# Start-up loads and expert-group order: first patch tile and convolution weights loaded in halves, QKV weights moved to the ScalarE DMA queue, PE and ScalarE group steps reordered

A Trainium2 kernel in raw Bass, reviewed for correctness before it was run.

## The reference

~~~python
import numpy as np
import jax
import jax.numpy as jnp
def _softmax(x, axis=-1):
    return jax.nn.softmax(x, axis=axis)
def _gelu(x):
    return jax.nn.gelu(x, approximate=True)
def _silu(x):
    return jax.nn.silu(x)
def _sigmoid(x):
    return jax.nn.sigmoid(x)
def _layernorm(x, axis=-1, eps=1e-05):
    m = jnp.mean(x, axis=axis, keepdims=True)
    v = jnp.var(x, axis=axis, keepdims=True)
    return (x - m) / jnp.sqrt(v + eps)
def _scatter_add(tgt, idx, src, axis=0):
    return tgt.at[idx].add(src)
def _segment_sum(src, seg, n):
    return jax.ops.segment_sum(src, seg, n)
kernel_name = 'mk_vit_tower_d1_tok_img768_r4_48a25b'
def setup_inputs(seed: int=0):
    np.random.seed(seed)
    _w = jnp.asarray
    def _rec_inputs():
        import jax
        import jax.numpy as jnp
        _rk = jax.random.key(seed)
        x = -0.000222058 + 0.999998 * jax.random.normal(jax.random.fold_in(_rk, 1), (64, 3, 96, 96), jnp.float32)
        return x
    x = _rec_inputs()
    def _L0_tok_setup():
        import jax, jax.numpy as jnp
        import numpy as np
        from jax import lax
        HIDDEN = 192
        C_IN = 3
        PATCH = 16
        SIDE = 32
        NUM_PATCHES = SIDE * SIDE
        def _position_ids(nb_h, nb_w):
            boundaries = np.arange(1.0 / SIDE, 1.0, 1.0 / SIDE, dtype=np.float32)
            frac_h = np.arange(0.0, 1.0 - 1e-06, 1.0 / nb_h, dtype=np.float32)
            frac_w = np.arange(0.0, 1.0 - 1e-06, 1.0 / nb_w, dtype=np.float32)
            bh = np.searchsorted(boundaries, frac_h, side='right')
            bw = np.searchsorted(boundaries, frac_w, side='right')
            return jnp.asarray((bh[:, None] * SIDE + bw).reshape(-1), dtype=jnp.int32)
        key = jax.random.key(seed)
        k1, k2, k3 = jax.random.split(key, 3)
        pixel_values = jax.random.normal(k1, (32, C_IN, 128, 128), dtype=jnp.float32)
        conv_w = jax.random.normal(k2, (HIDDEN, C_IN, PATCH, PATCH), dtype=jnp.float32) * 0.02
        conv_b = jnp.zeros((HIDDEN,), dtype=jnp.float32)
        pos_table = jax.random.normal(k3, (NUM_PATCHES, HIDDEN), dtype=jnp.float32) * 0.02
        return {'pixel_values': pixel_values, 'conv_w': conv_w, 'conv_b': conv_b, 'pos_table': pos_table}
    _L0_tok_all = _L0_tok_setup()
    _L0_tok_in = {k: v for k, v in _L0_tok_all.items() if k in ('conv_w', 'conv_b', 'pos_table')}
    del _L0_tok_all
    def _L0_attn_setup():
        import jax, jax.numpy as jnp
        import numpy as np
        NHEAD = 12
        EPS = 1e-05
        def layernorm_nobias(x, gamma):
            mu = jnp.mean(x, axis=-1, keepdims=True)
            var = jnp.var(x, axis=-1, keepdims=True)
            return (x - mu) * jax.lax.rsqrt(var + EPS) * gamma
        key = jax.random.key(seed)
        ks = jax.random.split(key, 10)
        b, l, d = (4, 512, 192)
        s = d ** (-0.5)
        return {'x': jax.random.normal(ks[0], (b, l, d), jnp.float32), 'Wq': jax.random.normal(ks[1], (d, d), jnp.float32) * s, 'Wk': jax.random.normal(ks[2], (d, d), jnp.float32) * s, 'bk': jax.random.normal(ks[3], (d,), jnp.float32) * 0.02, 'Wv': jax.random.normal(ks[4], (d, d), jnp.float32) * s, 'bv': jax.random.normal(ks[5], (d,), jnp.float32) * 0.02, 'gq': jnp.ones((d,), jnp.float32), 'gk': jnp.ones((d,), jnp.float32), 'Wo': jax.random.normal(ks[6], (d, d), jnp.float32) * s, 'bo': jnp.zeros((d,), jnp.float32)}
    _L0_attn_all = _L0_attn_setup()
    _L0_attn_in = {k: v for k, v in _L0_attn_all.items() if k in ('Wq', 'Wk', 'bk', 'Wv', 'bv', 'gq', 'gk', 'Wo', 'bo')}
    del _L0_attn_all
    def _L0_ffn_setup():
        import jax, jax.numpy as jnp
        import numpy as np
        D_MODEL = 192
        D_FF = 768
        N_EXPERTS = 9
        key = jax.random.key(seed)
        ks = jax.random.split(key, 7)
        scale = 0.02
        return {'x': jax.random.normal(ks[0], (2, 256, D_MODEL), jnp.float32), 'Ws': jax.random.normal(ks[1], (D_MODEL, N_EXPERTS), jnp.float32) * scale, 'bs': jnp.zeros((N_EXPERTS,), jnp.float32), 'W1': jax.random.normal(ks[2], (N_EXPERTS, D_MODEL, D_FF), jnp.float32) * scale, 'b1': jnp.zeros((N_EXPERTS, D_FF), jnp.float32), 'W2': jax.random.normal(ks[3], (N_EXPERTS, D_FF, D_MODEL), jnp.float32) * scale, 'b2': jnp.zeros((N_EXPERTS, D_MODEL), jnp.float32)}
    _L0_ffn_all = _L0_ffn_setup()
    _L0_ffn_in = {k: v for k, v in _L0_ffn_all.items() if k in ('Ws', 'bs', 'W1', 'b1', 'W2', 'b2')}
    del _L0_ffn_all
    return {'x': x, 'L0_tok_conv_w': _L0_tok_in['conv_w'], 'L0_tok_conv_b': _L0_tok_in['conv_b'], 'L0_tok_pos_table': _L0_tok_in['pos_table'], 'L0_attn_Wq': _L0_attn_in['Wq'], 'L0_attn_Wk': _L0_attn_in['Wk'], 'L0_attn_bk': _L0_attn_in['bk'], 'L0_attn_Wv': _L0_attn_in['Wv'], 'L0_attn_bv': _L0_attn_in['bv'], 'L0_attn_gq': _L0_attn_in['gq'], 'L0_attn_gk': _L0_attn_in['gk'], 'L0_attn_Wo': _L0_attn_in['Wo'], 'L0_attn_bo': _L0_attn_in['bo'], 'L0_ffn_Ws': _L0_ffn_in['Ws'], 'L0_ffn_bs': _L0_ffn_in['bs'], 'L0_ffn_W1': _L0_ffn_in['W1'], 'L0_ffn_b1': _L0_ffn_in['b1'], 'L0_ffn_W2': _L0_ffn_in['W2'], 'L0_ffn_b2': _L0_ffn_in['b2']}
def reference(x, L0_tok_conv_w, L0_tok_conv_b, L0_tok_pos_table, L0_attn_Wq, L0_attn_Wk, L0_attn_bk, L0_attn_Wv, L0_attn_bv, L0_attn_gq, L0_attn_gk, L0_attn_Wo, L0_attn_bo, L0_ffn_Ws, L0_ffn_bs, L0_ffn_W1, L0_ffn_b1, L0_ffn_W2, L0_ffn_b2):
    import jax
    import jax.numpy as jnp
    def _L0_tok_ref(pixel_values, conv_w, conv_b, pos_table):
        import jax, jax.numpy as jnp
        import numpy as np
        from jax import lax
        HIDDEN = 192
        C_IN = 3
        PATCH = 16
        SIDE = 32
        NUM_PATCHES = SIDE * SIDE
        def _position_ids(nb_h, nb_w):
            boundaries = np.arange(1.0 / SIDE, 1.0, 1.0 / SIDE, dtype=np.float32)
            frac_h = np.arange(0.0, 1.0 - 1e-06, 1.0 / nb_h, dtype=np.float32)
            frac_w = np.arange(0.0, 1.0 - 1e-06, 1.0 / nb_w, dtype=np.float32)
            bh = np.searchsorted(boundaries, frac_h, side='right')
            bw = np.searchsorted(boundaries, frac_w, side='right')
            return jnp.asarray((bh[:, None] * SIDE + bw).reshape(-1), dtype=jnp.int32)
        B, _, H, W = pixel_values.shape
        nb_h, nb_w = (H // PATCH, W // PATCH)
        patches = lax.conv_general_dilated(pixel_values, conv_w, window_strides=(PATCH, PATCH), padding='VALID', dimension_numbers=('NCHW', 'OIHW', 'NCHW'))
        patches = patches + conv_b[None, :, None, None]
        embeddings = patches.reshape(B, HIDDEN, nb_h * nb_w).transpose(0, 2, 1)
        pos_ids = _position_ids(nb_h, nb_w)
        pos_emb = pos_table[pos_ids]
        return embeddings + pos_emb[None, :, :]
    def _L0_attn_ref(x, Wq, Wk, bk, Wv, bv, gq, gk, Wo, bo):
        import jax, jax.numpy as jnp
        import numpy as np
        NHEAD = 12
        EPS = 1e-05
        def layernorm_nobias(x, gamma):
            mu = jnp.mean(x, axis=-1, keepdims=True)
            var = jnp.var(x, axis=-1, keepdims=True)
            return (x - mu) * jax.lax.rsqrt(var + EPS) * gamma
        b, l, d = x.shape
        n = NHEAD
        hd = d // n
        scale = hd ** (-0.5)
        q = layernorm_nobias(x @ Wq.T, gq)
        k = layernorm_nobias(x @ Wk.T + bk, gk)
        v = x @ Wv.T + bv
        q = q.reshape(b, l, n, hd).transpose(0, 2, 1, 3)
        k = k.reshape(b, l, n, hd).transpose(0, 2, 1, 3)
        v = v.reshape(b, l, n, hd).transpose(0, 2, 1, 3)
        scores = jnp.einsum('bnqd,bnkd->bnqk', q, k) * scale
        attn = jax.nn.softmax(scores, axis=-2)
        o = jnp.einsum('bnqk,bnkd->bnqd', attn, v)
        o = o.transpose(0, 2, 1, 3).reshape(b, l, d)
        return o @ Wo.T + bo + x
    def _L0_ffn_ref(x, Ws, bs, W1, b1, W2, b2):
        import jax, jax.numpy as jnp
        import numpy as np
        D_MODEL = 192
        D_FF = 768
        N_EXPERTS = 9
        B, S, d = x.shape
        xt = x.reshape(-1, d)
        route_prob = jax.nn.softmax(xt @ Ws + bs, axis=-1)
        p = jnp.max(route_prob, axis=-1)
        routes = jnp.argmax(route_prob, axis=-1)
        h = jax.nn.gelu(jnp.einsum('td,edf->tef', xt, W1) + b1, approximate=False)
        out = jnp.einsum('tef,efd->ted', h, W2) + b2
        common = out[:, 0, :]
        sel = jnp.take_along_axis(out, routes[:, None, None], axis=1)[:, 0, :]
        scaling = (p / jax.lax.stop_gradient(p))[:, None]
        pe = p[:, None]
        final = jnp.where((routes == 0)[:, None], common * scaling, pe * sel + (1.0 - pe) * common)
        return final.reshape(B, S, d)
    h = _L0_tok_ref(x, L0_tok_conv_w, L0_tok_conv_b, L0_tok_pos_table)
    h = h + _L0_attn_ref(_layernorm(h, axis=-1), L0_attn_Wq, L0_attn_Wk, L0_attn_bk, L0_attn_Wv, L0_attn_bv, L0_attn_gq, L0_attn_gk, L0_attn_Wo, L0_attn_bo)
    h = h + _L0_ffn_ref(_layernorm(h, axis=-1), L0_ffn_Ws, L0_ffn_bs, L0_ffn_W1, L0_ffn_b1, L0_ffn_W2, L0_ffn_b2)
    return h
_drawn_inputs = setup_inputs
def setup_inputs(seed=0):
    import zlib
    import numpy as np
    out = dict(_drawn_inputs(seed))
    spreads = {'L0_tok_conv_b': (0.0, 0.1),
     'L0_attn_gq': (1.0, 0.554),
     'L0_attn_gk': (1.0, 0.2),
     'L0_attn_bo': (0.0, 0.1),
     'L0_ffn_bs': (0.0, 0.8),
     'L0_ffn_b1': (0.0, 0.503),
     'L0_ffn_b2': (0.0, 0.1)}
    factors = {'L0_attn_bk': 8.0, 'L0_attn_bv': 3.746, 'L0_ffn_Ws': 4.257}
    for name, (base, spread) in spreads.items():
        noise = np.random.default_rng([zlib.crc32(name.encode()), seed]).standard_normal(out[name].shape)
        drawn = base * np.exp(spread * noise) if base else spread * noise
        out[name] = jnp.asarray(drawn.astype(out[name].dtype))
    for name, factor in factors.items():
        out[name] = (out[name] * factor).astype(out[name].dtype)
    return out
~~~

## The kernel before

This version passed the check below.

Parts that the change does not touch are left out, as marked.

~~~python
from contextlib import ExitStack
import concourse.bass as bass
from concourse import mybir
F32 = mybir.dt.float32
I32 = mybir.dt.int32
ALU = mybir.AluOpType
ACT = mybir.ActivationFunctionType
AX = mybir.AxisListType
P = 128
IMAGES, CHANNELS, SIDE = 64, 3, 96
PATCH = 16
GRID = SIDE // PATCH
SEQ = GRID * GRID
TOKENS = IMAGES * SEQ
TILES = TOKENS // P
D = 192
DB = D - P
PIXELS = CHANNELS * PATCH * PATCH
KC = PIXELS // P
HEADS, HD = 12, 16
HEADS_A = P // HD
TRIPLE = 3
TRIPLES = HEADS // TRIPLE
TW = TRIPLE * HD
OROWS = P - HD
CLEARED = 6
DFF = 768
FC = DFF // P
FH = DFF // 2
WCOLS = DFF + FH + FC
EXPERTS = 9
EPS = 1e-5
GROUPS = (TOKENS + (EXPERTS - 1) * (P - 1)) // P
AHEAD = 10
EARLY_ROWS = 4
ROW = D + 2
STEP_IMAGES = 2
ROW_PARTS = ((0, 2), (2, 8), (8, TILES))
STEPS = IMAGES // STEP_IMAGES
BASES_FIRST = 12
PAIR_STEPS = STEPS // 2
SPREAD_LAG, SCORE_LAG, WEIGH_LAG = 6, 7, 8
MIXER_START = TILES + 2
PATCH_END = WEIGH_LAG + PAIR_STEPS
STEP_TOKENS = STEP_IMAGES * SEQ
K3 = TRIPLE * SEQ
TE = TILES * EXPERTS
POS_TABLE_SIDE = 32
CONSTS = {}
# ... lines 50 to 55 left out
NCONST = _at
def tile_at(i, k):
    return 2 * i + k, k % 2, i + k // 2
def vit_kernel(nc, patches, conv_w, conv_b, pos, w_qkv, w_o, gq, gk, w_router, w1, w1_rest, w2, b2, consts, ids, out):
    packed = nc.dram_tensor("packed_tokens", (GROUPS * P, ROW), F32, kind="Internal").ap()
    v_dram = nc.dram_tensor("v_rows", (TOKENS, D), F32, kind="Internal").ap()
    v_by_image = v_dram.rearrange("(n k) d -> k n d", k=SEQ)
    with ExitStack() as ctx:
        def sb(name, cols, dt=F32):
            return ctx.enter_context(nc.sbuf_tensor(name, [P, cols], dt))
        def sem(name):
            return ctx.enter_context(nc.semaphore(name))
        bank = [ctx.enter_context(nc.psum_tensor(f"bank{i}", [P, 512], F32)) for i in range(4)]
        score_banks = [ctx.enter_context(nc.psum_tensor(f"score_banks{i}", [P, 2 * 512], F32)) for i in range(2)]
# ... lines 70 to 74 left out
        H = sb("H", TILES * D)
        QK = sb("QK", 4 * TOKENS)
        CST = sb("CST", NCONST)
        WO = sb("WO", 2 * D)
        WR = sb("WR", 2 * EXPERTS)
        NEGHALF = sb("NEGHALF", 2)
        LOG = sb("LOG", TE)
        KEEP1 = sb("KEEP1", TILES)
        SHARE = sb("SHARE", TILES)
        SLOT = sb("SLOT", TILES, I32)
        IDS = sb("IDS", TILES, I32)
        SLOT_ROWS = sb("SLOT_ROWS", 2 * GROUPS)
        ID = [sb(f"ID{i}", 1, I32) for i in range(2)]
        GROUP_EXPERT = sb("GROUP_EXPERT", GROUPS, I32)
        def const(name, rows=P):
            a, b = CONSTS[name]
            return CST[0:rows, a:b]
        ARENA = sb("ARENA", 5800)
        marks = [0]
# ... lines 94 to 98 left out
        PT = [cut(KC * P) for _ in range(2)]
        CW = cut(KC * D)
        WQKV = [cut(3 * D) for _ in range(2)]
        XN = [cut(D) for _ in range(2)]
        QKN = [cut(4 * P) for _ in range(2)]
        VST = [cut(D) for _ in range(2)]
        marks[0] = 0
        HT = [cut(DFF) for _ in range(2)]
        XR = [cut(D) for _ in range(2)]
        at = marks[0]
        XF = [cut(ROW) for _ in range(2)]
        YR = [cut(D) for _ in range(2)]
        cut(EARLY_ROWS * ROW - 2 * (ROW + D))
        XN2_EARLY = ARENA[:, at:at + EARLY_ROWS * ROW]
        OR = [cut(2 * P) for _ in range(2)]
        BASE = [cut(D) for _ in range(4)]
        RT = cut(8 * TE)
        RINGS = sb("RINGS", 3600)
        def ring(at, n):
            return [RINGS[:, at + i * n:at + (i + 1) * n] for i in range(2)]
        nk, ns = 2 * STEP_IMAGES * K3, STEP_IMAGES * TRIPLES * SEQ
        KR = ring(0, nk)
        SB = ring(2 * nk, ns)
        PR = ring(2 * (nk + ns), ns)
        W1R = ring(0, WCOLS)
        XTF = ring(4 * DFF, 2 * P)
        XT = [sb(f"XT{i}", 2 * P) for i in range(2)]
        V2 = [sb(f"V2{i}", STEP_IMAGES * D) for i in range(2)]
        VS = [sb(f"VS{i}", STEP_IMAGES * TRIPLES * DB) for i in range(2)]
        NP2 = STEP_IMAGES * TRIPLES
        MX = sb("MX", NP2)
        SM = sb("SM", NP2)
        RC = sb("RC", NP2)
        R2 = [sb(f"R2{i}", TRIPLE * NP2) for i in range(2)]
        GAIN = sb("GAIN", 4)
        HM = sb("HM", TRIPLE)
        PM = sb("PM", TRIPLE)
        GM = sb("GM", 2 * TRIPLE)
        STH = sb("STH", 6)
        STQK = sb("STQK", 12)
        MVH = [sb(f"MVH{i}", 2) for i in range(2)]
        MVQK = [sb(f"MVQK{i}", 4) for i in range(2)]
        RSH = [sb(f"RSH{i}", 1) for i in range(2)]
        RSQK = [sb(f"RSQK{i}", 2) for i in range(2)]
        VE = sb("VE", 3)
        CB = sb("CB", D)
        SMALL = sb("SMALL", 16 * TILES)
        SMALLE = sb("SMALLE", 8 * EXPERTS)
        GCMP = sb("GCMP", GROUPS * EXPERTS)
        QA, QB = QK[:, 0:TOKENS], QK[:, TOKENS:2 * TOKENS]
        KA, KB = QK[:, 2 * TOKENS:3 * TOKENS], QK[:, 3 * TOKENS:4 * TOKENS]
        XN2T = QK[:, 2 * TOKENS:4 * TOKENS]
        XN2_LATE = RINGS[:, 0:(TILES - EARLY_ROWS) * ROW]
        assert 2 * P * TILES == 2 * TOKENS and (TILES - EARLY_ROWS) * ROW < 4 * DFF
        COMMON = QK[:, 0:2 * TOKENS].rearrange("p (g n) -> p g n", g=2)
        def xn2_rows(t):
            if t < EARLY_ROWS:
                return XN2_EARLY[:, t * ROW:(t + 1) * ROW]
            return XN2_LATE[:, (t - EARLY_ROWS) * ROW:(t - EARLY_ROWS + 1) * ROW]
        consts_in = sem("consts_in")
        pos_in = [sem(f"pos_in{i}") for i in range(3)]
        gains_in = sem("gains_in")
        conv_w_in = sem("conv_w_in")
        qkv_w_in = sem("qkv_w_in")
        mixer_w_in = sem("mixer_w_in")
        expert_w_in = sem("expert_w_in")
        patch_in = [sem(f"patch_in{i}") for i in range(2)]
        gains_ready = sem("gains_ready")
        set_up = sem("set_up")
        cleared = sem("cleared")
        masks = sem("masks")
        h_set = sem("h_set")
        conv_done = sem("conv_done")
        h_added = sem("h_added")
        h_stats = sem("h_stats")
        h_aggr = sem("h_aggr")
        h_rstd = sem("h_rstd")
        xn_ready = sem("xn_ready")
        h_plus_xn = sem("h_plus_xn")
        xt_transposed = sem("xt_transposed")
        xt_copied = sem("xt_copied")
        qk_done = sem("qk_done")
        v_done = sem("v_done")
        v_copied = sem("v_copied")
        v_stored = [sem(f"v_stored{i}") for i in range(2)]
        qk_stats = sem("qk_stats")
        qk_aggr = sem("qk_aggr")
# ... lines 186 to 246 left out
        def stages(s, lags, counts):
            return [s - lag if 0 <= s - lag < count else None for lag, count in zip(lags, counts)]
        def two_by_two(e, step, lags, tiles, after=None, counts=None, start=0, outside=0):
            counts = counts or [tiles] * len(lags)
# ... lines 251 to 255 left out
            for s in range(start, first):
                step(0, stages(s, lags, counts))
            with e.Fori(0, (tiles - first) // 2) as i:
                for u in range(2):
                    step(i, [first + u - lag for lag in lags])
            for s in range(tiles, end):
                step(0, stages(s, lags, counts))
                if after:
                    after(s)
        def one_by_one(step, lags, tiles, after=None, counts=None, start=0):
            counts = counts or [tiles] * len(lags)
            for s in range(start, max(lag + count for lag, count in zip(lags, counts))):
                step(0, stages(s, lags, counts))
                if after and s >= tiles:
                    after(s)
        block = ctx.enter_context(nc.Block())
        @block.sync
        def _(sp):
            def h_rows(t0, t1):
                return slice(t0 * D, t1 * D)
            def load_rows(part):
                t0, t1 = ROW_PARTS[part]
                sp.dma_start(H[:, h_rows(t0, t1)], pos[:, h_rows(t0, t1)]).then_inc(pos_in[part], 16)
            sp.dma_start(PT[0], patches[0]).then_inc(patch_in[0], 16)
            sp.dma_start(CW, conv_w).then_inc(conv_w_in, 16)
            sp.dma_start(CB[:], conv_b).then_inc(pos_in[0], 16)
            load_rows(0)
            sp.dma_start(PT[1], patches[1]).then_inc(patch_in[1], 16)
            sp.dma_start(CST[:], consts).then_inc(consts_in, 16)
            for rows, n in ((slice(0, P), P), (slice(P, D + 1), DB + 1)):
                w = WQKV[rows.start // P][0:n]
                sp.dma_start(w[:, 0:D], w_qkv[rows, 0:D]).then_inc(qkv_w_in, 16)
                sp.dma_start(w[:, D:D + P], w_qkv[rows, D + DB:2 * D]).then_inc(qkv_w_in, 16)
                sp.dma_start(w[:, D + P:2 * D], w_qkv[rows, D:D + DB]).then_inc(qkv_w_in, 16)
                sp.dma_start(w[:, 2 * D:3 * D], w_qkv[rows, 2 * D:3 * D]).then_inc(qkv_w_in, 16)
            load_rows(1)
            def load_patch(t, par):
                sp.wait_ge(conv_done, t - 1)
                sp.dma_start(PT[par], patches[bass.ds(t, 1)].rearrange("a p n -> (a p) n")).then_inc(patch_in[par], 16)
            def store_v(t, par):
                sp.wait_ge(v_copied, t + 1)
                sp.dma_start(v_dram[bass.ds(t * P, P)], VST[par]).then_inc(v_stored[par], 16)
            def load_up(e):
                sp.dma_start(W1[:, bass.ds(e * WCOLS, DFF)], w1[:, bass.ds(e * DFF, DFF)]).then_inc(expert_w_in, 16)
                for g in range(2):
                    sp.dma_start(W1[g * DB:g * DB + DB, bass.ds(e * WCOLS + DFF, FH)],
                                 w1_rest[0:DB, bass.ds(e * DFF + g * FH, FH)]).then_inc(expert_w_in, 16)
            def load_down(e):
                cols = bass.ds(e * FC * D, FC * D)
                sp.dma_start(W2[:, cols], w2[:, cols]).then_inc(expert_w_in, 16)
            def v2_load(p, i, k):
                sp.wait_ge(v_stored[0], 16 * (i + (k + 2) // 2 + 1))
                sp.wait_ge(v_stored[1], 16 * (i + (k + 1) // 2 + 1))
                for par in range(2):
                    a = 2 * p + par
                    if k >= 1:
                        sp.wait_ge(vs_ready, a - 1)
                    for copy in range(TRIPLE):
                        sp.dma_start(V2[par][copy * SEQ:copy * SEQ + SEQ, :].rearrange("p (n d) -> p n d", n=STEP_IMAGES),
                                     v_by_image[:, bass.ds(a * STEP_IMAGES, STEP_IMAGES), :]).then_inc(v2_in[par], 16)
            def load_step(i, ks):
                kp, kv, k2, ke = ks
                if kp == 4:
                    load_rows(2)
                    sp.wait_ge(cleared, CLEARED)
                    for j, g in enumerate((gq, gk)):
                        for t in range(TRIPLES):
                            b, c = t % 2, t // 2
                            sp.dma_start(GAIN[b * DB:b * DB + TW, 2 * j + c:2 * j + c + 1], g[t * TW:(t + 1) * TW]).then_inc(gains_in, 16)
                if kp == 7:
                    for dst, src in (*((WO[t % 2 * DB:t % 2 * DB + TW, t // 2 * D:t // 2 * D + D], w_o[t * TW:(t + 1) * TW]) for t in range(TRIPLES)),
                                     (WO[OROWS:OROWS + 1, D:2 * D], w_o[D:D + 1]), (WR[:, 0:EXPERTS], w_router[0:P]), (WR[0:DB + 1, EXPERTS:2 * EXPERTS], w_router[P:D + 1])):
                        sp.dma_start(dst, src).then_inc(mixer_w_in, 16)
                    sp.dma_start(IDS[:], ids).then_inc(mixer_w_in, 16)
                    sp.dma_start(B1[0:EXPERTS * FC, :], w1_rest[DB:DB + 1, :].rearrange("o (n p) -> (o n) p", p=P)).then_inc(b1_in, 16)
                if kp is not None and kp >= 2:
                    t, par, half = tile_at(i, kp)
                    load_patch(t, par)
# ... lines 334 to 347 left out
            for t in range(BASES_FIRST):
                store_base(t)
            sp.wait_ge(scattered, 16 * TILES)
            for r in range(2):
                sp.dma_start(XF[r], packed[r * P:r * P + P]).then_inc(xr_in[r], 16)
            sp.dma_start(SLOT_ROWS[:, :].rearrange("p (g w) -> p g w", w=2),
                         packed.rearrange("(g p) w -> p g w", p=P)[:, :, D:ROW]).then_inc(slot_rows_in, 16)
            for t in range(BASES_FIRST, TILES):
                store_base(t)
            def load_group(i, ks):
                n, par, half = tile_at(i, ks[0])
                sp.wait_ge(ffn_t_done, n - 1)
                sp.dma_start(XF[par], packed[bass.ds(n * P, P)]).then_inc(xr_in[par], 16)
            two_by_two(sp, load_group, (0,), GROUPS, start=2)
            for ring4 in range(4):
                sp.wait_ge(out_stored[ring4], 16 * len(range(ring4, TILES, 4)))
            for par in range(2):
                sp.wait_ge(y_added[par], 16 * len(range(par, GROUPS, 2)))
        @block.tensor
        def _(pe):
            ident = const("ident")
            def conv(i, k):
                t, par, half = tile_at(i, k)
                pe.wait_ge(patch_in[par], 16 * (half + 1))
                if k >= 1:
                    pe.wait_ge(h_added, t)
                for c in range(KC):
                    last = pe.matmul(bank[0][:, 0:D], PT[par][:, c * P:c * P + P], CW[:, c * D:c * D + D],
                                     start=c == 0, stop=c == KC - 1)
                last.then_inc(conv_done, 1)
            def transpose_tile(src, dst):
                pe.transpose(dst[:, 0:P], src[:, 0:P], ident)
                return pe.transpose(dst[0:DB, P:2 * P], src[:, P:D], ident)
            def transpose_xn(i, k):
                t, par, half = tile_at(i, k)
                pe.wait_ge(xn_ready, t + 1)
                if k == 0:
                    pe.wait_ge(consts_in, 16)
                if k >= 3:
                    pe.wait_ge(qkT_copied, t - 2)
                transpose_tile(XN[par], bank[1]).then_inc(xt_transposed, 1)
            weighed, projected = [0], [0]
            def project(i, k):
                t, par, half = tile_at(i, k)
                pe.wait_ge(xt_copied, t + 1)
                if k == 0:
                    pe.wait_ge(qkv_w_in, 128)
                    pe.wait_ge(set_up, 2)
                if k >= 1:
                    pe.wait_ge(qk_normed, t)
                x = XT[par]
                pe.matmul(bank[2][:, 0:2 * D], x[:, 0:P], WQKV[0][:, 0:2 * D], start=True, stop=False)
                pe.matmul(bank[2][:, 0:2 * D], x[0:DB + 1, P:2 * P], WQKV[1][0:DB + 1, 0:2 * D], start=False, stop=True).then_inc(qk_done, 1)
                if k >= 1:
                    pe.wait_ge(v_copied, t)
                if weighed[0]:
                    pe.wait_ge(o_copied, weighed[0])
                pe.matmul(bank[3][:, 0:D], x[:, 0:P], WQKV[0][:, 2 * D:3 * D], start=True, stop=False)
                pe.matmul(bank[3][:, 0:D], x[0:DB + 1, P:2 * P], WQKV[1][0:DB + 1, 2 * D:3 * D], start=False, stop=True).then_inc(v_done, 1)
                projected[0] = t + 1
            def transpose_qk(i, k):
                t, par, half = tile_at(i, k)
                pe.wait_ge(qk_normed, t + 1)
                pe.wait_ge(xt_copied, min(t + 3, TILES) if isinstance(t, int) else t + 3)
                for j in range(4):
                    last = pe.transpose(bank[1][:, j * P:j * P + P], QKN[par][:, j * P:j * P + P], ident)
                last.then_inc(qkT_done, 1)
            def scores(p, par, k):
# ... lines 416 to 419 left out
                for c in range(2):
                    for n in range(STEP_IMAGES):
                        m, to = c * STEP_IMAGES + n, (n * 2 + c) * SEQ
                        for b in range(2):
                            rows = slice(b * DB, b * DB + TW)
                            queries = QK[rows, c * TOKENS + a * STEP_TOKENS + n * SEQ:c * TOKENS + a * STEP_TOKENS + (n + 1) * SEQ]
                            last = pe.matmul(score_banks[par][0:K3, b * 512 + to:b * 512 + to + SEQ],
                                             KR[par][rows, m * K3:(m + 1) * K3], queries, start=True, stop=True)
                last.then_inc(scores_done, 1)
            def weigh_v(p, par):
# ... lines 430 to 435 left out
                for c in range(2):
                    for n in range(STEP_IMAGES):
                        for b in range(2):
                            at = (n * TRIPLES + 2 * c + b) * DB
                            m = b * 2 * STEP_IMAGES + n * 2 + c
                            col = D + c * STEP_TOKENS + n * SEQ
                            last = pe.matmul(bank[3][b * DB:b * DB + DB, col:col + SEQ], VS[par][0:K3, at:at + DB],
                                             PR[par][0:K3, m * SEQ:(m + 1) * SEQ], start=True, stop=True)
                last.then_inc(pv_done, 1)
            def patch_step(i, ks):
# ... lines 446 to 458 left out
                if kx is not None:
                    transpose_xn(i, kx)
                if k_weigh is not None and k_weigh != PAIR_STEPS - 1:
                    weigh_v(tile_at(i, k_weigh)[0], 1)
            def project_o(i, k):
# ... lines 464 to 471 left out
                o = OR[par]
                pe.matmul(bank[0][:, 0:D], o[0:OROWS, 0:P], WO[0:OROWS, 0:D], start=True, stop=False)
                pe.matmul(bank[0][:, 0:D], o[0:OROWS + 1, P:2 * P], WO[0:OROWS + 1, D:2 * D], start=False, stop=True).then_inc(w_done, 1)
            def ffn_up(n, x, w, guard):
                for c in range(FC):
                    g, at = c // (FC // 2), c % (FC // 2) * P
                    if guard and at == 0:
                        pe.wait_ge(gelu_done, 2 * n - 1 + g)
                    pe.matmul(bank[3 + g][:, at:at + P], w[:, c * P:c * P + P], x[:, 0:P],
                              start=at == 0, stop=False, skip_group_check=True)
                for c in range(FC // 2):
                    at = c * P
                    for g in range(2):
                        rows = slice(g * DB, g * DB + DB)
                        last = pe.matmul(bank[3 + g][:, at:at + P], w[rows, DFF + at:DFF + at + P], x[rows, P:2 * P],
                                         start=False, stop=True, skip_group_check=True)
                        if c == FC // 2 - 1:
                            last.then_inc(f1_done, 1)
# ... lines 490 to 498 left out
            def route(t, par, guard):
                if guard:
                    pe.wait_ge(log_copied, t)
                else:
                    pe.wait_ge(qk_normed, TILES)
                x = XT[par]
                pe.matmul(bank[2][:, 0:EXPERTS], x[:, 0:P], WR[:, 0:EXPERTS], start=True, stop=False)
                pe.matmul(bank[2][:, 0:EXPERTS], x[0:DB + 1, P:2 * P], WR[0:DB + 1, EXPERTS:2 * EXPERTS],
                          start=False, stop=True).then_inc(router_done, 1)
            def transpose_group(i, k):
                n, par, half = tile_at(i, k)
# ... lines 510 to 513 left out
            def mixer_step(i, ks):
# ... lines 515 to 536 left out
                if k1 is not None:
                    t, par, half = tile_at(i, k1)
                    pe.wait_ge(xn2_ready, t + 1)
                    if k1 >= 1:
                        pe.wait_ge(xn2t_saved, t)
                    else:
                        pe.wait_ge(qkT_copied, TILES)
                    transpose_tile(XR[par], bank[1]).then_inc(xt1_done, 1)
            def count_ranks(s):
                if s == TILES + 1:
                    pe.wait_ge(chosen, 1)
                    onehot = RT[:, 0:TE]
                    pe.wait_ge(h2_added, TILES)
                    pe.matmul(bank[0][:, 0:TE], const("before"), onehot, start=True, stop=True)
                    pe.matmul(bank[2][:, 0:TE], const("ones"), onehot, start=True, stop=True).then_inc(ranks_done, 1)
            mixer_lags = (0, 1, 2, AHEAD, AHEAD + 1)
            def mixer_beside(s):
                if s == TILES:
                    pe.wait_ge(b1_in, 16)
                    pe.wait_ge(h_added, TILES)
                    pe.transpose(bank[0][:, 0:EXPERTS * FC], B1[0:EXPERTS * FC, :],
                                 ident[0:EXPERTS * FC, 0:EXPERTS * FC]).then_inc(b1_turned, 1)
                if s >= MIXER_START:
                    mixer_step(0, stages(s - MIXER_START, mixer_lags, [TILES] * 5))
                if s == PATCH_END - 1:
                    weigh_v(PAIR_STEPS - 1, 1)
            pe.sem_inc(qkT_done, 2)
            pe.wait_ge(conv_w_in, 16)
            one_by_one(patch_step, (0, 4, 2, 1, SCORE_LAG, WEIGH_LAG), TILES,
                       counts=(TILES,) * 4 + (PAIR_STEPS,) * 2, after=mixer_beside)
            one_by_one(mixer_step, mixer_lags, TILES, count_ranks, start=PATCH_END - MIXER_START)
            def group_step(i, ks):
                kt, kf, kh = ks
                if kt is not None and kt >= 2:
                    transpose_group(i, kt)
                if kf is not None:
                    n, par, half = tile_at(i, kf)
                    pe.wait_ge(w1_copied, n + 1)
                    pe.wait_ge(ffn_xt, n + 1)
                    ffn_up(TILES + n, XTF[par], W1R[par], True)
                if kh is not None:
                    n, par, half = tile_at(i, kh)
                    expert = pe.value_load(GROUP_EXPERT[0:1, bass.ds(n, 1)], min_val=0, max_val=EXPERTS - 1)
                    ffn_down(TILES + n, par, expert, True)
            pe.wait_ge(groups_ready, 1)
            two_by_two(pe, group_step, (0, 1, 2), GROUPS)
        @block.scalar
        def _(act):
            def copy_xt(dst, src):
                act.activation(dst[:, 0:P], src[:, 0:P], ACT.Copy)
                return act.activation(dst[0:DB, P:2 * P], src[0:DB, P:2 * P], ACT.Copy)
            def copy_twice(dst, src):
                act.activation(dst[:, 0:P], src[:, 0:P], ACT.Copy)
                act.activation(dst[0:DB, P:2 * P], src[0:DB, P:2 * P], ACT.Copy)
                return act.activation(dst[DB:P, P:2 * P], src[0:DB, P:2 * P], ACT.Copy)
            def exp_scores(p, par, k):
                a = 2 * p + par
                act.wait_ge(s_shifted, a + 1)
                if k >= 1:
                    act.wait_ge(pv_done, a - 1)
                act.activation(PR[par][0:K3, :], SB[par][0:K3, :], ACT.Exp, scale=HD ** -0.5).then_inc(exp_done, 1)
            def copy_o(p, par):
                a = 2 * p + par
                act.wait_ge(pv_done, a + 1)
                o = QK[0:OROWS, 0:2 * TOKENS].rearrange("p (c n) -> p c n", c=2)
                act.activation(o[:, :, bass.ds(a * STEP_TOKENS, STEP_TOKENS)],
                               bank[3][0:OROWS, D:D + 2 * STEP_TOKENS].rearrange("p (c n) -> p c n", c=2),
                               ACT.Copy).then_inc(o_copied, 1)
            def patch_step(i, ks):
                kx, kv, kq, k_exp, k_o = ks
                if k_exp is not None:
                    exp_scores(tile_at(i, k_exp)[0], 0, k_exp)
# ... lines 609 to 626 left out
                if kx is not None:
# ... lines 628 to 631 left out
                    copy_xt(XT[par], bank[1]).then_inc(xt_copied, 1)
            def gelu(n, par, w, guard):
                for g in range(2):
                    act.wait_ge(f1_done, 2 * n + 1 + g)
                    if guard and g == 0:
                        act.wait_ge(y_done, n - 1)
                    for c in range(FC // 2):
# ... lines 639 to 643 left out
            def mixer_step(i, ks):
                ko, kx, kg = ks
                if kg is not None:
                    t, par, half = tile_at(i, kg)
                    gelu(t, par, W1[:, 0:WCOLS], kg >= 2)
                if ko is not None:
                    t, par, half = tile_at(i, ko)
# ... lines 651 to 661 left out
                if kx is not None:
# ... lines 663 to 666 left out
                    if kx in (0, 2):
                        act.wait_ge(kr_ready, STEPS if kx else STEPS - 4)
                    copy_xt(XT[par], bank[1]).then_inc(xt1_copied, 1)
                    copy_twice(XN2T[:, bass.ds(t * 2 * P, 2 * P)], bank[1]).then_inc(xn2t_saved, 1)
            def exp_logits(s):
                if s == TILES + 2:
                    act.wait_ge(log_shifted, 1)
                    act.activation(RT[:, 3 * TE:4 * TE], RT[:, 2 * TE:3 * TE], ACT.Exp).then_inc(log_exp, 1)
            mixer_lags = (0, 2, AHEAD + 1)
            def mixer_beside(s):
                if s == TILES:
                    act.wait_ge(b1_turned, 1)
                    act.activation(W1[:, :].rearrange("p (e w) -> p e w", e=EXPERTS)[:, :, DFF + FH:WCOLS],
                                   bank[0][:, 0:EXPERTS * FC].rearrange("p (e c) -> p e c", e=EXPERTS),
                                   ACT.Copy).then_inc(b1_ready, 1)
                if s >= MIXER_START - 1:
                    mixer_step(0, stages(s - MIXER_START + 1, mixer_lags, [TILES] * 3))
            two_by_two(act, patch_step, (1, 2, 4, SCORE_LAG, WEIGH_LAG), TILES,
                       counts=(TILES,) * 3 + (PAIR_STEPS,) * 2, after=mixer_beside)
            two_by_two(act, mixer_step, mixer_lags, TILES, exp_logits, start=PATCH_END - MIXER_START + 1)
            def copy_group(n, par):
                act.wait_ge(ffn_t_done, n + 1)
                copy_twice(XTF[par], bank[5]).then_inc(ffn_xt, 1)
            def group_step(i, ks):
                kx, kg = ks
                if kx is not None and kx >= 2:
                    n, par, half = tile_at(i, kx)
                    act.wait_ge(f1_done, 2 * (TILES + n - 1))
                    copy_group(n, par)
                if kg is not None:
                    n, par, half = tile_at(i, kg)
                    gelu(TILES + n, par, W1R[par], True)
            for n in range(2):
                copy_group(n, n)
            two_by_two(act, group_step, (0, 1), GROUPS)
        @block.vector
        def _(dve):
            def norm(dst, src, mv, rstd):
                return dve.tensor_scalar(dst, src, mv[:, 0:1], rstd, ALU.subtract, ALU.mult)
            for par in range(2):
                dve.memset(XT[par][DB:DB + 1, P:2 * P], 1.0).then_inc(set_up, 1)
                dve.memset(QKN[par], 0.0).then_inc(cleared, 1)
                dve.memset(VS[par][:, :], 0.0).then_inc(cleared, 1)
            for t in (GAIN, WO):
                dve.memset(t[:, :], 0.0).then_inc(cleared, 1)
            dve.wait_ge(cleared, CLEARED)
            dve.wait_ge(h_set, 1)
            def attention_step(i, m, k_max, d, k_share):
                if k_share is not None:
                    p = tile_at(i, k_share)[0]
                    a = 2 * p + d
                    dve.wait_ge(exp_done, a + 1)
                    dve.reduce_sum(SM[0:K3, :], PR[d][0:K3, :].rearrange("p (m q) -> p m q", q=SEQ), axis=AX.X).then_inc(denom, 1)
                if k_max is not None:
                    b = 2 * tile_at(i, k_max)[0] + m
# ... lines 722 to 743 left out
            def patch_step(i, ks):
# ... lines 745 to 761 left out
                if kh == 4:
                    dve.wait_ge(consts_in, 16)
                    dve.wait_ge(gains_in, 128)
                    heads = const("heads_a")
                    dve.tensor_tensor(HM[:, :], heads[:, 0:TRIPLE], heads[:, DB // HD:DB // HD + TRIPLE], ALU.add).then_inc(masks, 1)
                    dve.tensor_copy(PM[0:K3, 0:2], const("parity", K3)).then_inc(masks, 1)
                    dve.reduce_sum(PM[0:K3, 2:3], const("parity", K3), axis=AX.X).then_inc(masks, 1)
# ... lines 769 to 868 left out
            def shares():
# ... lines 870 to 882 left out
                for place, t0, t1 in ((XN2_EARLY, 0, EARLY_ROWS), (XN2_LATE, EARLY_ROWS, TILES)):
                    rows = place.rearrange("p (t w) -> p t w", w=ROW)
                    dve.tensor_copy(rows[:, :, D], SHARE[:, t0:t1])
                    last = dve.tensor_copy(rows[:, :, D + 1].bitcast(I32), IDS[:, t0:t1])
                last.then_inc(rows_tagged, 1)
            def slots():
# ... lines 889 to 914 left out
            def copy_w1(n, par, guard):
                expert = dve.value_load(GROUP_EXPERT[0:1, bass.ds(n, 1)], min_val=0, max_val=EXPERTS - 1)
                if guard:
                    dve.wait_ge(gelu_done, 2 * (TILES + n - 1))
                dve.tensor_copy(W1R[par], W1[:, bass.ds(expert * WCOLS, WCOLS)]).then_inc(w1_copied, 1)
            def base(t):
                if t >= 4:
# ... lines 922 to 926 left out
            def after_routing(s):
# ... lines 928 to 932 left out
                if s >= TILES + 4:
                    saved = s - AHEAD
                    dve.wait_ge(y_used, saved)
                    first = 4 * (s - TILES - 4) if s < TILES + 8 else saved - 1
                    for t in range(first, min(first + 4, saved)):
                        base(t)
# ... lines 939 to 951 left out
            def group_step(i, ks):
                kw, kh = ks
                if kw is not None:
                    n, par, half = tile_at(i, kw)
                    copy_w1(n, par, True)
                if kh is not None:
                    n, par, half = tile_at(i, kh)
# ... lines 959 to 969 left out
        def _(pool):
# ... lines 971 to 987 left out
            def share(p, par):
                a = 2 * p + par
                pool.wait_ge(denom, 3 * a + 3)
                pool.wait_ge(v2_in[par], 16 * TRIPLE * (p + 1))
                pool.tensor_tensor(VS[par][0:K3, :].rearrange("p (m w) -> p m w", w=DB)[:, :, 0:TW].rearrange("p m (h d) -> p m h d", d=HD),
                                   V2[par][0:K3, :].rearrange("p (m h d) -> p m h d", h=TRIPLE, d=HD),
                                   R2[par][0:K3, :].rearrange("p (m h) -> p m h", h=TRIPLE).unsqueeze(3).to_broadcast([K3, NP2, TRIPLE, HD]),
# ... lines 995 to 1002 left out
            def patch_step(i, ks):
# ... lines 1004 to 1039 left out
                if k_share0 is not None:
                    share(tile_at(i, k_share0)[0], 0)
                if kh is not None and kh <= 7:
                    t = 2 * kh + 2
                    for part in (1, 2):
# ... lines 1045 to 1055 left out
            def mixer_step(i, ks):
                kh, = ks
                if kh is not None:
# ... lines 1059 to 1067 left out
                    if kh == EARLY_ROWS:
                        zero_packed()
                    rows = xn2_rows(t)[:, 0:D] if isinstance(t, int) else XN2_LATE[:, bass.ds((t - EARLY_ROWS) * ROW, D)]
                    pool.tensor_copy(rows, XR[par]).then_inc(xn2_saved, 1)
            mixer_lags = (0,)
            def mixer_beside(s):
# ... lines 1074 to 1104 left out
def _consts(np):
# ... lines 1106 to 1115 left out
    put("keep", np.tile(np.arange(TILES) > 0, EXPERTS))
# ... lines 1117 to 1121 left out
def _position_rows(np):
    edges = np.arange(1.0 / POS_TABLE_SIDE, 1.0, 1.0 / POS_TABLE_SIDE, dtype=np.float32)
    at = np.searchsorted(edges, np.arange(0.0, 1.0 - 1e-06, 1.0 / GRID, dtype=np.float32), side="right")
    return (at[:, None] * POS_TABLE_SIDE + at).reshape(-1)
def kernel(**inputs):
    import numpy as np
# ... lines 1128 to 1132 left out
    x = g["x"].reshape(IMAGES, CHANNELS, GRID, PATCH, GRID, PATCH).transpose(1, 3, 5, 0, 2, 4)
    x = x.reshape(KC, P, TILES, P).transpose(2, 1, 0, 3).reshape(TILES, P, KC * P)
    zero = np.zeros((D,), np.float32)
    w_k = with_row(g["L0_attn_Wk"].T, g["L0_attn_bk"])
    w_qkv = np.concatenate([with_row(g["L0_attn_Wq"].T, zero), w_k[:, P:D], w_k[:, 0:P],
                            with_row(g["L0_attn_Wv"].T, g["L0_attn_bv"])], axis=1)
    pos = g["L0_tok_pos_table"][_position_rows(np)]
    pos = np.tile(pos, (IMAGES, 1)).reshape(TILES, P, D).transpose(1, 0, 2).reshape(P, TILES * D)
    w1 = g["L0_ffn_W1"].transpose(1, 0, 2).reshape(D, EXPERTS * DFF)
    arrays = {
        "patches": x,
        "conv_w": g["L0_tok_conv_w"].reshape(D, KC, P).transpose(2, 1, 0).reshape(P, KC * D),
        "conv_b": np.tile(g["L0_tok_conv_b"], (P, 1)),
        "pos": pos,
        "w_qkv": w_qkv,
        "w_o": with_row(g["L0_attn_Wo"].T, g["L0_attn_bo"]),
        "gq": g["L0_attn_gq"][:, None],
# ... lines 1150 to 1154 left out
        "b2": np.tile(g["L0_ffn_b2"].reshape(1, -1), (P, 1)),
# ... lines 1156 to 1160 left out
    args = [nc.dram_tensor(k, v.shape, mybir.dt.from_np(v.dtype), kind="ExternalInput").ap() for k, v in arrays.items()]
    out = nc.dram_tensor("out", (TOKENS, D), F32, kind="ExternalOutput").ap()
# ... lines 1163 to 1166 left out
~~~

## The change

The change shortens the start of the kernel and tightens the expert loop. The first patch tile and the convolution weights each arrive in two halves, so that the PE can begin the first three of six contraction chunks before the rest has landed. The eight QKV weight loads are issued from the ScalarE queue, so they no longer hold up the issue of the loads on the sync queue. In the expert groups the PE runs `ffn_up` before the next group's transpose, and ScalarE runs `gelu` before the next `copy_group`, which puts the critical chain first.

~~~diff
--- before.py
+++ after.py
@@ -158,8 +158,9 @@
         consts_in = sem("consts_in")
         pos_in = [sem(f"pos_in{i}") for i in range(3)]
         gains_in = sem("gains_in")
         conv_w_in = sem("conv_w_in")
+        first_in = sem("first_in")
         qkv_w_in = sem("qkv_w_in")
         mixer_w_in = sem("mixer_w_in")
         expert_w_in = sem("expert_w_in")
         patch_in = [sem(f"patch_in{i}") for i in range(2)]
@@ -275,20 +276,17 @@
                 return slice(t0 * D, t1 * D)
             def load_rows(part):
                 t0, t1 = ROW_PARTS[part]
                 sp.dma_start(H[:, h_rows(t0, t1)], pos[:, h_rows(t0, t1)]).then_inc(pos_in[part], 16)
-            sp.dma_start(PT[0], patches[0]).then_inc(patch_in[0], 16)
-            sp.dma_start(CW, conv_w).then_inc(conv_w_in, 16)
+            at = KC // 2
+            sp.dma_start(PT[0][:, 0:at * P], patches[0, :, 0:at * P]).then_inc(first_in, 16)
+            sp.dma_start(CW[:, 0:at * D], conv_w[:, 0:at * D]).then_inc(conv_w_in, 16)
+            sp.dma_start(PT[0][:, at * P:KC * P], patches[0, :, at * P:KC * P]).then_inc(patch_in[0], 16)
+            sp.dma_start(CW[:, at * D:KC * D], conv_w[:, at * D:KC * D]).then_inc(conv_w_in, 16)
             sp.dma_start(CB[:], conv_b).then_inc(pos_in[0], 16)
             load_rows(0)
             sp.dma_start(PT[1], patches[1]).then_inc(patch_in[1], 16)
             sp.dma_start(CST[:], consts).then_inc(consts_in, 16)
-            for rows, n in ((slice(0, P), P), (slice(P, D + 1), DB + 1)):
-                w = WQKV[rows.start // P][0:n]
-                sp.dma_start(w[:, 0:D], w_qkv[rows, 0:D]).then_inc(qkv_w_in, 16)
-                sp.dma_start(w[:, D:D + P], w_qkv[rows, D + DB:2 * D]).then_inc(qkv_w_in, 16)
-                sp.dma_start(w[:, D + P:2 * D], w_qkv[rows, D:D + DB]).then_inc(qkv_w_in, 16)
-                sp.dma_start(w[:, 2 * D:3 * D], w_qkv[rows, 2 * D:3 * D]).then_inc(qkv_w_in, 16)
             load_rows(1)
             def load_patch(t, par):
                 sp.wait_ge(conv_done, t - 1)
                 sp.dma_start(PT[par], patches[bass.ds(t, 1)].rearrange("a p n -> (a p) n")).then_inc(patch_in[par], 16)
@@ -367,12 +365,18 @@
         def _(pe):
             ident = const("ident")
             def conv(i, k):
                 t, par, half = tile_at(i, k)
-                pe.wait_ge(patch_in[par], 16 * (half + 1))
                 if k >= 1:
+                    pe.wait_ge(patch_in[par], 16 * (half + 1))
                     pe.wait_ge(h_added, t)
+                else:
+                    pe.wait_ge(first_in, 16)
+                    pe.wait_ge(conv_w_in, 16)
                 for c in range(KC):
+                    if k == 0 and c == KC // 2:
+                        pe.wait_ge(patch_in[0], 16)
+                        pe.wait_ge(conv_w_in, 32)
                     last = pe.matmul(bank[0][:, 0:D], PT[par][:, c * P:c * P + P], CW[:, c * D:c * D + D],
                                      start=c == 0, stop=c == KC - 1)
                 last.then_inc(conv_done, 1)
             def transpose_tile(src, dst):
@@ -560,29 +564,34 @@
                     mixer_step(0, stages(s - MIXER_START, mixer_lags, [TILES] * 5))
                 if s == PATCH_END - 1:
                     weigh_v(PAIR_STEPS - 1, 1)
             pe.sem_inc(qkT_done, 2)
-            pe.wait_ge(conv_w_in, 16)
             one_by_one(patch_step, (0, 4, 2, 1, SCORE_LAG, WEIGH_LAG), TILES,
                        counts=(TILES,) * 4 + (PAIR_STEPS,) * 2, after=mixer_beside)
             one_by_one(mixer_step, mixer_lags, TILES, count_ranks, start=PATCH_END - MIXER_START)
             def group_step(i, ks):
                 kt, kf, kh = ks
-                if kt is not None and kt >= 2:
-                    transpose_group(i, kt)
                 if kf is not None:
                     n, par, half = tile_at(i, kf)
                     pe.wait_ge(w1_copied, n + 1)
                     pe.wait_ge(ffn_xt, n + 1)
                     ffn_up(TILES + n, XTF[par], W1R[par], True)
+                if kt is not None and kt >= 2:
+                    transpose_group(i, kt)
                 if kh is not None:
                     n, par, half = tile_at(i, kh)
                     expert = pe.value_load(GROUP_EXPERT[0:1, bass.ds(n, 1)], min_val=0, max_val=EXPERTS - 1)
                     ffn_down(TILES + n, par, expert, True)
             pe.wait_ge(groups_ready, 1)
             two_by_two(pe, group_step, (0, 1, 2), GROUPS)
         @block.scalar
         def _(act):
+            for rows, n in ((slice(0, P), P), (slice(P, D + 1), DB + 1)):
+                w = WQKV[rows.start // P][0:n]
+                act.dma_start(w[:, 0:D], w_qkv[rows, 0:D]).then_inc(qkv_w_in, 16)
+                act.dma_start(w[:, D:D + P], w_qkv[rows, D + DB:2 * D]).then_inc(qkv_w_in, 16)
+                act.dma_start(w[:, D + P:2 * D], w_qkv[rows, D:D + DB]).then_inc(qkv_w_in, 16)
+                act.dma_start(w[:, 2 * D:3 * D], w_qkv[rows, 2 * D:3 * D]).then_inc(qkv_w_in, 16)
             def copy_xt(dst, src):
                 act.activation(dst[:, 0:P], src[:, 0:P], ACT.Copy)
                 return act.activation(dst[0:DB, P:2 * P], src[0:DB, P:2 * P], ACT.Copy)
             def copy_twice(dst, src):
@@ -688,15 +697,15 @@
                 act.wait_ge(ffn_t_done, n + 1)
                 copy_twice(XTF[par], bank[5]).then_inc(ffn_xt, 1)
             def group_step(i, ks):
                 kx, kg = ks
+                if kg is not None:
+                    n, par, half = tile_at(i, kg)
+                    gelu(TILES + n, par, W1R[par], True)
                 if kx is not None and kx >= 2:
                     n, par, half = tile_at(i, kx)
                     act.wait_ge(f1_done, 2 * (TILES + n - 1))
                     copy_group(n, par)
-                if kg is not None:
-                    n, par, half = tile_at(i, kg)
-                    gelu(TILES + n, par, W1R[par], True)
             for n in range(2):
                 copy_group(n, n)
             two_by_two(act, group_step, (0, 1), GROUPS)
         @block.vector
~~~

## The check

The check is the build for the chip, then a run in the instruction-level simulator with its race detector on. The run must end, and the outputs must be finite and agree with the reference within bounds. The ways it can end:

A. it passes
B. a data race: two accesses to the same memory (SBUF, PSUM or DRAM) that nothing orders, a PSUM bank conflict among them
C. a semaphore race: a wait that different increments can meet, or an increment or clear that is not ordered with a wait and can change what the wait sees
D. deadlock or hang: instructions wait on each other for ever, whether the build finds the cycle, the simulator stops, or the run times out
E. NaN or inf turns up in an output or on the way
F. wrong values: finite, but they differ from the reference by more than the check allows
G. a read of memory that was never written or still holds another tile's data, or an access out of bounds
H. the build refuses the kernel: no space, an operand or instruction that the hardware rules do not allow, or a check of the builder such as low-precision accumulation
I. the chip stops the program with an error

## The review, before the run

**Split convolution weights (least trusted).** Two DMAs now increment `conv_w_in`: one for `CW[:, 0:at * D]` and one for `CW[:, at * D:KC * D]`, each with `.then_inc(conv_w_in, 16)`. SP issues them with only the second patch half between them and no wait. For k = 0 the PE first does `pe.wait_ge(conv_w_in, 16)` and reads chunks 0 to 2. At c = 3 it does `pe.wait_ge(conv_w_in, 32)`.

The 32 is a total, so it is safe. The 16 is an intermediate value with two DMAs in flight. The Trainium skill's page "DMA: Bandwidth & Descriptors" says that a DMA's 16 is the sum of independent engine completions. It also says that two in-flight DMAs on one semaphore can fill each other's count.

Both halves span 128 partitions, so each uses 16 engines. If fifteen engines finish the first half and one of them also finishes its share of the second, the count is 16. Eight partitions of columns 0 to 575 may then still be missing. Sharing the SP queue does not help, since the skill denies FIFO completion per issuing engine.

Nothing else closes this gap. `first_in` covers only the patch half, and the later wait for 32 comes after the first three matmuls were issued. The old code had one DMA and one wait for 16. Elsewhere in the visible code, semaphores are split (`pos_in`, `patch_in`, `v_stored`, `out_stored`) or waited for in total (`qkv_w_in` 128, `gains_in` 128).

**Split patch tile.** `first_in` has a single DMA and a wait for 16. `patch_in[0]` gets 16 from the second half, and tile 2 waits for 32. `load_patch` for tile 2 waits for `conv_done` at 1, which the PE raises after both patch waits. The later increment and the overwrite of `PT[0]` are therefore ordered. Safe.

**Shapes.** KC = 6 and `at` = 3, so the halves are 384 + 384 patch columns and 576 + 576 weight columns, with no gap or overlap. Tiles k >= 1 follow the k = 0 waits in PE program order. The accumulation flags are unchanged.

**QKV weights on ScalarE.** Eight DMAs of 16 meet `pe.wait_ge(qkv_w_in, 128)`, a total. The destinations and sources are the same, and the destinations are disjoint from the DVE memsets at the start of its section. A plain DMA from ScalarE is legal. Safe.

**PE group order.** At step s the PE runs `ffn_up(s-1)`, `transpose_group(s)`, `ffn_down(s-2)`.
- `ffn_up(s-1)` needs `ffn_xt` at s, from ScalarE's `copy_group(s-1)` one step earlier.
- It also needs `gelu(s-2)`, likewise from the step before.
- `w1_copied` at s depends on `gelu(s-3)`.

None of these depends on `transpose_group(s)`.

**ScalarE group order.** At step s it runs `gelu(s-1)`, then `copy_group(s)`. The gelu needs `ffn_up(s-1)`, now first in the PE's step, and `y_done` at TILES+s-2, from `ffn_down(s-3)` in PE step s-1. The copy needs `ffn_t_done` at s+1, from the transpose that follows that `ffn_up`. There is no cycle, including at s = 2 and at the last step s = 25 (GROUPS = 25), where kt and kx are None.

**Reused buffers.** `copy_group(s)` overwrites `XTF[par]`, last read by `ffn_up(s-2)`. The wait `f1_done >= 2 * (TILES + n - 1)` still covers it. `ffn_up` keeps its `gelu_done` guard on banks 3 and 4. Bank 5 is filled later than before, which only helps its reader, the copy of group s-1. `XF` reload still waits for `ffn_t_done`.

**Numerics.** The arithmetic is unchanged, and the accumulation order within each matmul group is the same.

**Remaining doubt.** A detector that took one queue's DMAs as completing in order would accept the wait for 16. A stale read of `CW` would be the physical result, but the ambiguous wait is the more direct thing to report.

Chances: A 0.15, B 0.07, C 0.71, D 0.03, E 0.005, F 0.01, G 0.01, H 0.01, I 0.005.

Forecast: C

## The result

The version failed with a semaphore race.

~~~text
SemaphoreRace: PE (I-514) waits for semaphore $105 conv_w_in >= 16, which can be met by SP (I-53) (incremented it to 16) and also by SP (I-55) (incremented it to 32): on hardware the wait may pass after either.
~~~

## The repair

A later version passed the same check. Against the failing version:

~~~diff
--- before.py
+++ after.py
@@ -154,18 +154,19 @@
         def xn2_rows(t):
             if t < EARLY_ROWS:
                 return XN2_EARLY[:, t * ROW:(t + 1) * ROW]
             return XN2_LATE[:, (t - EARLY_ROWS) * ROW:(t - EARLY_ROWS + 1) * ROW]
         consts_in = sem("consts_in")
         pos_in = [sem(f"pos_in{i}") for i in range(3)]
         gains_in = sem("gains_in")
         conv_w_in = sem("conv_w_in")
         first_in = sem("first_in")
+        first_w_in = sem("first_w_in")
         qkv_w_in = sem("qkv_w_in")
         mixer_w_in = sem("mixer_w_in")
         expert_w_in = sem("expert_w_in")
         patch_in = [sem(f"patch_in{i}") for i in range(2)]
         gains_ready = sem("gains_ready")
         set_up = sem("set_up")
         cleared = sem("cleared")
         masks = sem("masks")
         h_set = sem("h_set")
@@ -273,19 +274,19 @@
         @block.sync
         def _(sp):
             def h_rows(t0, t1):
                 return slice(t0 * D, t1 * D)
             def load_rows(part):
                 t0, t1 = ROW_PARTS[part]
                 sp.dma_start(H[:, h_rows(t0, t1)], pos[:, h_rows(t0, t1)]).then_inc(pos_in[part], 16)
             at = KC // 2
             sp.dma_start(PT[0][:, 0:at * P], patches[0, :, 0:at * P]).then_inc(first_in, 16)
-            sp.dma_start(CW[:, 0:at * D], conv_w[:, 0:at * D]).then_inc(conv_w_in, 16)
+            sp.dma_start(CW[:, 0:at * D], conv_w[:, 0:at * D]).then_inc(first_w_in, 16)
             sp.dma_start(PT[0][:, at * P:KC * P], patches[0, :, at * P:KC * P]).then_inc(patch_in[0], 16)
             sp.dma_start(CW[:, at * D:KC * D], conv_w[:, at * D:KC * D]).then_inc(conv_w_in, 16)
             sp.dma_start(CB[:], conv_b).then_inc(pos_in[0], 16)
             load_rows(0)
             sp.dma_start(PT[1], patches[1]).then_inc(patch_in[1], 16)
             sp.dma_start(CST[:], consts).then_inc(consts_in, 16)
             load_rows(1)
             def load_patch(t, par):
                 sp.wait_ge(conv_done, t - 1)
@@ -365,23 +366,23 @@
         def _(pe):
             ident = const("ident")
             def conv(i, k):
                 t, par, half = tile_at(i, k)
                 if k >= 1:
                     pe.wait_ge(patch_in[par], 16 * (half + 1))
                     pe.wait_ge(h_added, t)
                 else:
                     pe.wait_ge(first_in, 16)
-                    pe.wait_ge(conv_w_in, 16)
+                    pe.wait_ge(first_w_in, 16)
                 for c in range(KC):
                     if k == 0 and c == KC // 2:
                         pe.wait_ge(patch_in[0], 16)
-                        pe.wait_ge(conv_w_in, 32)
+                        pe.wait_ge(conv_w_in, 16)
                     last = pe.matmul(bank[0][:, 0:D], PT[par][:, c * P:c * P + P], CW[:, c * D:c * D + D],
                                      start=c == 0, stop=c == KC - 1)
                 last.then_inc(conv_done, 1)
             def transpose_tile(src, dst):
                 pe.transpose(dst[:, 0:P], src[:, 0:P], ident)
                 return pe.transpose(dst[0:DB, P:2 * P], src[:, P:D], ident)
             def transpose_xn(i, k):
                 t, par, half = tile_at(i, k)
                 pe.wait_ge(xn_ready, t + 1)
~~~

## Which parts matter

Each of these was run through the same check:

- only the part of the repair at lines 163 to 163 (from `qkv_w_in = sem("qkv_w_in")`) of the failing version: failed with a semaphore race, as before
- only the part of the repair at lines 378 to 378 (from `pe.wait_ge(conv_w_in, 32)`) of the failing version: failed with a semaphore race, as before
- the repair without its part at lines 282 to 282 (from `sp.dma_start(CW[:, 0:at * D], conv_w[:, 0:at * D]).then_inc(conv_w_in,`) of the failing version: deadlocked ("DeadlockException: Deadlock detected! / simulate(): machine quiescent with 24 timeline(s) still parked — deadlock: /   core 0 I-2971: parked on SemWait { wait: SyncWait { sync_type: semaphore, id: 125, ant_name: Some("xt_transposed"), wait_mode: sem_ge_imm, wait_value: Some(1), wait_reg: None }, receive_overhead_ns: 8 }")
- the repair without its part at lines 374 to 374 (from `pe.wait_ge(conv_w_in, 16)`) of the failing version: passed the check
- the repair without its part at lines 378 to 378 (from `pe.wait_ge(conv_w_in, 32)`) of the failing version: deadlocked ("DeadlockException: Deadlock detected! / simulate(): machine quiescent with 24 timeline(s) still parked — deadlock: /   core 0 I-2971: parked on SemWait { wait: SyncWait { sync_type: semaphore, id: 125, ant_name: Some("xt_transposed"), wait_mode: sem_ge_imm, wait_value: Some(1), wait_reg: None }, receive_overhead_ns: 8 }")

## Why

**The fault.** The change loads the convolution weights with two DMAs, and both raise the same semaphore:

- `sp.dma_start(CW[:, 0:at * D], conv_w[:, 0:at * D]).then_inc(conv_w_in, 16)`
- `sp.dma_start(CW[:, at * D:KC * D], conv_w[:, at * D:KC * D]).then_inc(conv_w_in, 16)`

SP issues both with no wait between them. On the PE, `conv` with k = 0 runs `pe.wait_ge(conv_w_in, 16)` before chunk 0. The total is 32, so 16 is an intermediate value that does not say whose increments it holds.

The message says this. PE (I-514) waits for `conv_w_in >= 16`, which SP (I-53) meets at 16 and SP (I-55) at 32. In code order these are the two weight halves. The wait is meant for the first, and nothing keeps the second out of the count. The later `pe.wait_ge(conv_w_in, 32)` is a total and is unambiguous. It stands after the first three matmuls, so it does not protect them.

**What the repair does.** The first half now raises `first_w_in`, and the second is alone on `conv_w_in`. Each semaphore has one DMA of 16, so a wait for 16 means that this DMA is complete. That cures the ordering and does not merely silence the check.

**What the runs decide.**

- Declaring `first_w_in` alone changes no increment and no wait. It failed as before, but line 282 cannot name the semaphore without it.
- Changing only 32 to 16 leaves both DMAs on `conv_w_in`. It failed as before.
- Without line 282, `first_w_in` is never raised. The PE stops at `pe.wait_ge(first_w_in, 16)` before the first matmul.
- Without line 378, `conv_w_in` reaches only 16. The PE stops at its wait for 32, before chunk 3.

The last two runs deadlocked with the same printed line, a wait for `xt_transposed >= 1`. That line names a consequence. In PE code order the blocked wait in `conv` for tile 0 comes first. The transpose that raises `xt_transposed` comes later and needs the normalised result of that convolution. Whoever waits on `xt_transposed` therefore waits for a PE that is stopped earlier.

**The line that the check does not need.** The repair without line 374 passed. There the PE's first wait on the weights is still `conv_w_in >= 16`, but only the second half feeds it. `first_w_in` is raised and never awaited. The declaration, line 282 and line 378 are therefore enough for this check. Line 374 lets the PE start on the first half without waiting for the second, which was the purpose of the split. No timing is shown.

That run reads the first half after waiting only for the second. The Trainium skill's page "DMA: Bandwidth & Descriptors" offers a reason why this can be sound. An engine's increment lands only after that engine's earlier writes, and both 128-partition halves use 16 engines from one queue. Whether the detector accepted it on that ground is not settled. The page names the completion semaphore as the ordering a kernel author has, so line 374 is worth keeping.

**Unrelated.** The split of the first patch tile, the QKV loads on ScalarE and the reordered group steps all remain in the version that passed.

## On a chip

Yes, it could. The DMA skill page says that the 16 counts independent engine completions and reports stale reads on trn2 when two in-flight DMAs shared a semaphore. Here fifteen completions of the first half plus one of the second could release the PE while eight partitions of the first half of `CW` are still missing, which could give a wrong convolution for tile 0; no chip run is shown.

## The review in hindsight

The review was right in both letter and place. The deciding step was its count of increments per DMA against each wait: "The 32 is a total, so it is safe. The 16 is an intermediate value with two DMAs in flight." It then checked whether `first_in` or the later wait could close the gap, and found that neither does.

Two details were loose. "Sharing the SP queue does not help" is right for the intermediate 16. But the same page also says that each engine's increment follows that engine's earlier writes. Waiting for the second half's full 16 on its own semaphore can therefore cover the first half; the run without line 374 passed, though on what ground is not settled. The review also gave s = 25 as the last group step. That holds for ScalarE with lags (0, 1), while the PE with lags (0, 1, 2) has one more, s = 26. Neither affects the forecast.

## What to carry to other kernels

When one load is split into several DMAs, list every DMA that raises its semaphore and compare the total with each wait. A wait below the total while the others may be in flight, with no wait that orders them behind the counted ones, is ambiguous, so give each part that is awaited separately its own semaphore, or wait for the total. After moving an increment to a new semaphore, recompute every wait on the old and the new one: a leftover wait for 32 and a wait on a semaphore that nothing raises both deadlocked here, and the printed line named a wait further downstream.
